# A change to a kernel

A Trainium2 kernel in raw Bass for eight cores. Each change is traced through the code before it is run; then its result is given, and at the end why.

## The inputs

From the reference program:

~~~python
kernel_name = 'mk_seq_preln_d1_jaxref_1024_f81518'
def setup_inputs(seed: int = 0):
    np.random.seed(seed)
    _w = jnp.asarray
    def _L0_attn_setup():
        import jax, jax.numpy as jnp
        import numpy as np
        EPS = 1e-08
        key = jax.random.key(seed)
        k0, k1, k2, k3 = jax.random.split(key, 4)
        B, S, D = (8, 2048, 1024)
        scale = 1.0 / np.sqrt(D)
        x = jax.random.normal(k0, (B, S, D), dtype=jnp.float32)
        Wq = jax.random.normal(k1, (D, D), dtype=jnp.float32) * scale
        Wk = jax.random.normal(k2, (D, D), dtype=jnp.float32) * scale
        Wv = jax.random.normal(k3, (D, D), dtype=jnp.float32) * scale
        return {'x': x, 'Wq': Wq, 'Wk': Wk, 'Wv': Wv}
    _L0_attn_in = _L0_attn_setup()
    def _L0_ffn_setup():
        import jax, jax.numpy as jnp
        import numpy as np
        BLOCK = 16
        _GRID = jnp.array([0.0, 0.5, 1.0, 1.5, 2.0, 3.0, 4.0, 6.0], dtype=jnp.float32)
        _MID = jnp.array([0.25, 0.75, 1.25, 1.75, 2.5, 3.5, 5.0], dtype=jnp.float32)
        def fp4_quant_dequant(x):
            shape = x.shape
            xb = x.reshape(shape[:-1] + (shape[-1] // BLOCK, BLOCK))
            scale = jnp.max(jnp.abs(xb), axis=-1, keepdims=True) / 6.0
            scale = jnp.maximum(scale, jnp.float32(1e-12))
            xn = xb / scale
            idx = jnp.searchsorted(_MID, jnp.abs(xn))
            q = _GRID[idx] * jnp.sign(xn) * scale
            return q.reshape(shape)
        def fp4_linear(x, w):
            xq = fp4_quant_dequant(x)
            wq = fp4_quant_dequant(w)
            return jnp.einsum('bsk,nk->bsn', xq, wq)
        key = jax.random.key(seed)
        k1, k2, k3, k4 = jax.random.split(key, 4)
        H, I = (1024, 2816)
        x = jax.random.normal(k1, (4, 4096, H), dtype=jnp.float32)
        w_gate = jax.random.normal(k2, (I, H), dtype=jnp.float32) * 0.02
        w_up = jax.random.normal(k3, (I, H), dtype=jnp.float32) * 0.02
        w_down = jax.random.normal(k4, (H, I), dtype=jnp.float32) * 0.02
        return {'x': x, 'w_gate': w_gate, 'w_up': w_up, 'w_down': w_down}
    _L0_ffn_in = _L0_ffn_setup()
    _d = {
        "L0_attn_x": _L0_attn_in["x"],
        "L0_attn_Wq": _L0_attn_in["Wq"],
        "L0_attn_Wk": _L0_attn_in["Wk"],
        "L0_attn_Wv": _L0_attn_in["Wv"],
        "L0_ffn_w_gate": _L0_ffn_in["w_gate"],
        "L0_ffn_w_up": _L0_ffn_in["w_up"],
        "L0_ffn_w_down": _L0_ffn_in["w_down"],
    }
    _x0 = _d["L0_attn_x"]
    _d["L0_attn_x"] = jax.random.normal(jax.random.fold_in(jax.random.key(seed), 1), (32, 2048, 1024), dtype=_x0.dtype)
    del _x0
    return _d
~~~

## The kernel

This version passes the check below. Parts that the changes do not touch are left out, as marked.

~~~python
import numpy as np
import ml_dtypes
import contextlib
import concourse.bass as bass
import concourse.mybir as mybir
from concourse.bass_utils import run_bass_kernel_spmd
dt = mybir.dt
F32, F16, I16 = dt.float32, dt.float16, dt.int16
ALU = mybir.AluOpType
ACT = mybir.ActivationFunctionType
AX = mybir.AxisListType
D = 1024
DFF = 2816
NCORES = 8
_c = np.float64(np.pi) / 512.0
PI_HI = float(np.float32(_c))
PI_LO = float(np.float32(_c - np.float64(np.float32(_c))))
SCALE_UP = 16384.0
ACT_CONSTS = [1e-8]
INV_N2 = 2.0 / 1024.0
_CONST_CACHE = {}
# ... lines 22 to 37 stand in the diff
    NT = nb * (seq // 128)
    NCH = seq // 128
    rows = nb * seq
    nc = bass.Bass("TRN2", target_bir_lowering=False)
    h_x = nc.dram_tensor("x", [rows, D], F32, kind="ExternalInput").ap()
    h_wq = nc.dram_tensor("wq", [D, D], F32, kind="ExternalInput").ap()
    h_wk = nc.dram_tensor("wk", [D, D], F32, kind="ExternalInput").ap()
    h_wv = nc.dram_tensor("wv", [D, D], F32, kind="ExternalInput").ap()
# ... lines 46 to 52 stand in the diff
    h_wuT = nc.dram_tensor("wuT", [128, 8 * DFF], F16, kind="Internal").ap()
    h_wdT = nc.dram_tensor("wdT", [128, 22 * D], F16, kind="Internal").ap()
    es = contextlib.ExitStack()
    SB = lambda n, s, d=F32: es.enter_context(nc.sbuf_tensor(n, s, d))
    SEM = lambda n: es.enter_context(nc.semaphore(n))
    cpool = SB("cpool", [128, len(ACT_CONSTS)])
    for i, v in enumerate(ACT_CONSTS):
        nc.const_aps.register(F32, v, cpool[:, i:i + 1])
    u16 = SB("u16", [128, 128], F16)
    r16 = SB("r16", [128, 128], F16)
    mhalf = SB("mhalf", [128, 1])
    NXA = 6
    NQ = 2
    stats = SB("stats", [128, 12])
# ... lines 67 to 77 stand in the diff
    rs2 = [SB(f"rs2_{r}", [128, 1]) for r in range(2)]
    nm2 = [SB(f"nm2_{r}", [128, 1]) for r in range(2)]
    xbm = SB("xbm", [128, 64])
    xsd = SB("xsd", [128, 64])
    xiv = SB("xiv", [128, 64])
    hbm = SB("hbm", [128, 64])
    hsd = SB("hsd", [128, 64])
    hiv = SB("hiv", [128, 64])
    PSA = [es.enter_context(nc.psum_tensor(f"psa{i}", [128, D], F32)) for i in range(3)]
# ... lines 87 to 100 stand in the diff
        fkq = [SA(f"fkq_{r}", [128, 2, D], F16) for r in range(2)]
        qraw = [SA(f"qraw_{i}", [128, D]) for i in range(2)]
        qn = SA("qn", [128, D], F16)
        q16 = [SA(f"q16_{i}", [128, D], F16) for i in range(2)]
# ... lines 105 to 111 stand in the diff
        uu = SA("uu", [128, 2, D])
        nn = SA("nn", [128, 2, 514], F16)
        kq = [SA(f"kq_{r}", [128, 2, D], F16) for r in range(2)]
        z_s = [SA(f"z_{r}", [128, D], F16) for r in range(2)]
        zx = SA("zx", [128, D], F16)
        wx = SA("wx", [128, D], F16)
        w_s = [SA(f"w_{r}", [128, D], F16) for r in range(2)]
        wT = [SA(f"wT_{r}", [128, 8, 128], F16) for r in range(2)]
    SB2 = SB
    WuT = SB2("wuT_sb", [128, 8 * DFF], F16)
    WdT = SB2("wdT_sb", [128, 22 * D], F16)
    NX = 5
    xr = [SB2(f"xr_{i}", [128, D]) for i in range(1, NX)]
    xr = [SB2("xr_0", [128, D])] + xr
    xf = SB2("xf", [128, D])
    xn = SB2("xn", [128, D], F16)
    xq = [SB2(f"xq_{r}", [128, D], F16) for r in range(2)]
    xqT = [SB2(f"xqT_{r}", [128, 8, 128], F16) for r in range(2)]
    sil = [SB2(f"sil_{i}", [128, 512]) for i in range(3)]
    hf = [SB2(f"hf_{m}", [128, 1024]) for m in range(3)]
    hn = SB2("hn", [128, 1024], F16)
    hq = [SB2(f"hq_{m}", [128, 1024], F16) for m in range(2)]
    hqT = [SB2(f"hqT_{r}", [128, 22, 128], F16) for r in range(2)]
    JCH = [(o, min(512, DFF - o)) for o in range(0, DFF, 512)]
    SEC = [(0, 1024), (1024, 1024), (2048, 768)]
    NJ = len(JCH)
    jobs = [("u", i, 0, D) for i in range(22)] + [("g", i, 0, D) for i in range(22)]
    for i in range(8):
        for off in range(0, DFF, D):
            jobs.append(("d", i, off, min(D, DFF - off)))
    NW = len(jobs)
    h_wsrc = {"g": h_wg, "u": h_wu, "d": h_wd}
    NQST = [sum(1 for j in range(r, NW, 2) if jobs[j][0] != "g") for r in range(2)]
    NPRE = 8
    def jobs_of(i):
        if i < 0:
            return list(range(NPRE))
        return [NPRE + i] if NPRE + i < NW else []
    PRO = NT - 3
# ... lines 151 to 163 stand in the diff
    s_un, s_z, s_w, s_x2 = map(SEM, ("un", "z", "w", "x2"))
# ... lines 165 to 170 stand in the diff
    s_wd = [SEM(f"wd{m}") for m in range(3)]
    s_xr = [SEM(f"xr{i}") for i in range(NX)]
    s_bn2, s_rs2, s_xf = map(SEM, ("bn2", "rs2", "xf"))
    s_xqz = SEM("xqz")
    s_xqT = [SEM(f"xqT{r}") for r in range(2)]
    s_hqT = [[SEM(f"hqT{r}{m}") for m in range(3)] for r in range(2)]
    s_gu, s_sil, s_h, s_hqz = map(SEM, ("gu", "sil", "h", "hqz"))
    s_dn, s_res = map(SEM, ("dn", "res"))
    s_out = [SEM(f"out{i}") for i in range(NX)]
    def b3(ap):
# ... lines 181 to 186 stand in the diff
        nbk = w // 16
        v.tensor_reduce(bm[:, 0:nbk], b3(src), AX.X, ALU.max,
                        apply_absolute_value=True).then_inc(sem, 1)
        v.wait_ge(sem, base + 1)
        v.tensor_scalar(sd[:, 0:nbk], bm[:, 0:nbk], SCALE_UP / 6.0, SCALE_UP * 1e-12,
                        ALU.mult, ALU.max).then_inc(sem, 1)
        v.wait_ge(sem, base + 2)
        v.reciprocal(iv[:, 0:nbk], sd[:, 0:nbk]).then_inc(sem, 1)
        v.wait_ge(sem, base + 3)
        v.tensor_tensor(b3(dst), b3(src), bc(iv[:, 0:nbk], nbk), ALU.mult).then_inc(sem, 1)
    def quant_bits(v, n16, sem, base):
        bits = n16.bitcast(I16)
        v.wait_ge(sem, base + 4)
        v.tensor_scalar(bits, bits, 255.0, None, ALU.add).then_inc(sem, 1)
        v.wait_ge(sem, base + 5)
        v.tensor_scalar(bits, bits, -512, None, ALU.bitwise_and).then_inc(sem, 1)
    def quant_b(v, n16, sd, dst, w, sem, base):
        nbk = w // 16
        quant_bits(v, n16, sem, base)
        v.wait_ge(sem, base + 6)
        v.tensor_tensor(b3(dst), b3(n16), bc(sd[:, 0:nbk], nbk), ALU.mult).then_inc(sem, 1)
    def row(t):
        return t * 128
    def xrload(sp, t):
        if t >= NX:
            sp.wait_ge(s_out[t % NX], 16 * (t // NX))
        sp.wait_ge(s_st[t % NXA], 16 * (t // NXA + 1))
# ... lines 214 to 219 left out
    def wu_load(g):
        for j, (o, w) in enumerate(JCH):
            g.dma_start(WuT[:, 8 * o:8 * (o + w)], h_wuT[:, 8 * o:8 * (o + w)]).then_inc(s_wu[j], 16)
    def wd_load(g):
        for m, (o, w) in enumerate(SEC):
# ... lines 225 to 241 left out
            hT(t, 2)
        for i in range(NX):
            n = len(range(i, NT, NX))
            if n:
                sp.wait_ge(s_out[i], 16 * n)
    def stats2(g, t):
        r = t % 2
        g.wait_ge(s_bn2, 3 * t + 3)
        if t >= 2:
            g.wait_ge(s_xf, t - 1)
        g.tensor_scalar(ve2[r][:], mv2[r][:, 1:2], 1e-5, None, ALU.add).then_inc(s_rs2, 1)
        g.wait_ge(s_rs2, 3 * t + 1)
        g.tensor_tensor(rs2[r][:], ve2[r][:], mhalf[:], ALU.pow).then_inc(s_rs2, 1)
        g.wait_ge(s_rs2, 3 * t + 2)
# ... lines 256 to 262 stand in the diff
            g.wait_ge(s_res, t + 1)
            g.dma_start(h_out[row(t):row(t) + 128, :], xr[t % NX][:]).then_inc(s_out[t % NX], 16)
        stats2(g, 1)
        xstore(g, NT - 1)
        g.wait_ge(s_inv, NT)
        for i in range(NXA):
            g.wait_ge(s_st[i], 16 * len(range(i, NT, NXA)))
        wd_load(g)
        for t in range(NT):
            if t >= 2:
                store(t - 2)
            if t + 2 < NT:
                stats2(g, t + 2)
        store(NT - 2)
        store(NT - 1)
    def xnorm(s, t):
        s.wait_ge(s_rs2, 3 * t + 3)
# ... lines 280 to 286 stand in the diff
        def silu(t, j):
            o, w = JCH[j]
            n = NJ * t + j
            s.wait_ge(s_gu, n + 1)
            if n >= 3:
                s.wait_ge(s_h, n - 2)
            s.activation(sil[n % 3][:, 0:w], PSF(n)[:, 0:w], ACT.Silu).then_inc(s_sil, 1)
        for t in range(NT):
            for j in range(NJ):
                silu(t, j)
                if j == 0 and t == 0:
                    xnorm(s, 1)
                if j == (4 if t == 0 else 2) and t + 2 < NT:
# ... lines 300 to 309 left out
    def xquant_a(v, t):
        v.wait_ge(s_xf, t + 1)
        if t >= 1:
            v.wait_ge(s_xqz, 7 * t)
        quant_a(v, xf[:], xbm, xsd, xiv, xn[:], D, s_xqz, 7 * t)
    def xquant_b(v, t):
        if t >= 2:
            v.wait_ge(s_xqT[t % 2], 16 * (t // 2))
        elif t == 0:
            for r in range(2):
                v.wait_ge(s_qT[r], 16 * len(range(r, NW, 2)))
        quant_b(v, xn[:], xsd, xq[t % 2][:], D, s_xqz, 7 * t)
    def inv_dst(t):
# ... lines 323 to 332 stand in the diff
            n = NJ * t + j
            m = j // 2
            v.wait_ge(s_sil, n + 1)
            if t >= 1:
                v.wait_ge(s_hqz, 7 * (3 * (t - 1) + m) + 4)
            v.tensor_tensor(hf[m][:, o - 1024 * m:o - 1024 * m + w], sil[n % 3][:, 0:w],
                            PSF(n)[:, 512:512 + w], ALU.mult).then_inc(s_h, 1)
        def hquant_a(t, m):
            o, w = SEC[m]
            n = 3 * t + m
            v.wait_ge(s_h, NJ * t + 2 * m + 2)
            if n >= 1:
                v.wait_ge(s_hqz, 7 * n)
            quant_a(v, hf[m][:, 0:w], hbm, hsd, hiv, hn[:, 0:w], w, s_hqz, 7 * n)
        def hquant_b(t, m):
            o, w = SEC[m]
            n = 3 * t + m
            if n >= 2:
                t2, m2 = divmod(n - 2, 3)
                v.wait_ge(s_hqT[t2 % 2][m2], 16 * (t2 // 2 + 1))
            quant_b(v, hn[:, 0:w], hsd, hq[n % 2][:, 0:w], w, s_hqz, 7 * n)
        def tail(t):
            v.wait_ge(s_dn, t + 1)
            v.tensor_tensor(xr[t % NX][:], xr[t % NX][:], PSD[:], ALU.add).then_inc(s_res, 1)
# ... lines 357 to 391 left out
            hquant_b(t, 1)
            hquant_a(t, 2)
            hquant_b(t, 2)
        tail(NT - 2)
        tail(NT - 1)
    def PSF(n):
        return PSA[(n + NT + 2) % 3]
    def gu(pe, t, j):
        o, w = JCH[j]
        n = NJ * t + j
        r = t % 2
        if j == 0:
            pe.wait_ge(s_xqT[r], 16 * (t // 2 + 1))
# ... lines 405 to 411 stand in the diff
            pe.wait_ge(s_h, n - 2)
        for kk in range(8):
            pe.matmul(PSF(n)[:, 0:w], xqT[r][:, kk, :],
                      WgT[:, kk * DFF + o: kk * DFF + o + w],
                      start=(kk == 0), stop=(kk == 7))
            mm = pe.matmul(PSF(n)[:, 512:512 + w], xqT[r][:, kk, :],
                           WuT[:, 8 * o + kk * w: 8 * o + (kk + 1) * w],
                           start=(kk == 0), stop=(kk == 7))
        mm.then_inc(s_gu, 1)
    def ffn_tensor(pe):
        def down(t):
            r = t % 2
            for m in range(3):
                pe.wait_ge(s_hqT[r][m], 16 * (t // 2 + 1))
                if t == 0:
                    pe.wait_ge(s_wd[m], 16)
# ... lines 428 to 434 stand in the diff
                                   WdT[:, gk * D + hh * 512: gk * D + (hh + 1) * 512],
                                   start=(gk == 0), stop=(gk == 21))
            mm.then_inc(s_dn, 1)
        for t in range(NT):
            for j in range(NJ):
                if t > 0 or j > 2:
                    gu(pe, t, j)
            if t >= 1:
                down(t - 1)
        down(NT - 1)
    block = es.enter_context(nc.Block())
    def sync(sp):
        def xload(t):
            i = t % NXA
            if t >= NXA:
                sp.wait_ge(s_st[i], 16 * (t // NXA))
            sp.dma_start(x_sb[i][:], h_x[row(t):row(t) + 128, :]).then_inc(s_x[i], 16)
        def xlT(t):
            r = t % 2
            sp.wait_ge(s_xln, t + 1)
            if t >= 2:
                sp.wait_ge(s_v, t - 1)
            sp.dma_start_transpose(xlnT[r][:], xln[r][:]).then_inc(s_xlT[r], 16)
        def wTr(t):
            r = t % 2
            sp.wait_ge(s_w, 4 * t + 4)
            if t >= 2:
                sp.wait_ge(s_inv, t - 1)
            sp.dma_start_transpose(wT[r][:], w_s[r][:]).then_inc(s_wT[r], 16)
# ... lines 464 to 476 stand in the diff
                if nst(j, r) > 0:
                    sp.wait_ge(s_qst[r], 16 * nst(j, r))
                dst = qT[r][:, 0:wid // 128, :]
            sp.dma_start_transpose(dst, q16[r][:, 0:wid]).then_inc(s_qT[r], 16)
        def qstore(j):
            m, i, off, wid = jobs[j]
            r = j % 2
            if m == "g":
                return
            sp.wait_ge(s_qT[r], 16 * (j // 2 + 1))
            if m == "u":
                o, w = JCH[i * 128 // 512]
                c = i * 128 - o
                dst = h_wuT[:, 8 * o:8 * (o + w)].rearrange("p (k n) -> p k n", k=8)[:, :, c:c + 128]
            else:
                k0 = off // 128
                dst = h_wdT.rearrange("p (k n) -> p k n", k=22)[:, k0:k0 + wid // 128,
# ... lines 494 to 518 stand in the diff
        sp.wait_ge(s_gpe, 24)
        prev = []
        for i in range(NT + 1):
            if i + 2 < NT:
                xload(i + 2)
            cur = jobs_of(i)
            for j in prev:
                qtrans(j)
            if i == PRO + 2:
                xqtr(sp, 0)
            if 1 <= i and i + 1 < NT:
                xlT(i + 1)
            for j in prev:
                qstore(j)
# ... lines 533 to 536 left out
            if i == NT:
                sp.wait_ge(s_v, NT)
                xrload(sp, 1)
                xrload(sp, 2)
            if i >= 1:
                wTr(i - 1)
            for j in cur:
                if j + 2 < NW:
                    qload(j + 2)
            prev = cur
        ffn_sync(sp)
    def gpsimd(g):
        for i, cv in enumerate(ACT_CONSTS):
# ... lines 550 to 572 stand in the diff
                            ALU.add).then_inc(s_ua, 1)
# ... lines 574 to 588 stand in the diff
                wu_load(g)
# ... lines 590 to 596 stand in the diff
                wq_scale(j)
            if i == PRO:
                stats2(g, 0)
        ffn_gpsimd(g)
    def scalar(s):
        def normx(t):
# ... lines 603 to 627 stand in the diff
            r = i % 2
            s.wait_ge(s_k, i + 1)
            if i >= 2:
                s.wait_ge(s_un, 2 * (i - 1))
            s.copy(fkq[r][:, 0, :], PSA[(4 * i) % 3][:]).then_inc(s_ek, 1)
            if 1 <= i and i + 1 < NT:
                normx(i + 1)
            s.wait_ge(s_q, i + 1)
            s.copy(fkq[r][:, 1, :], PSA[(4 * i + 1) % 3][:]).then_inc(s_eq, 1)
            s.wait_ge(s_ek, i + 1)
            s.wait_ge(s_eq, i + 1)
            if i >= 1:
                s.wait_ge(s_ch, 4 * i)
# ... lines 641 to 644 left out
            s.copy(fv[r][:], PSA[(4 * i + 2) % 3][:]).then_inc(s_ev, 1)
            u = uu[:, :, 0:513]
            s.wait_ge(s_ua, i + 1)
            s.activation(u, u, ACT.Ln).then_inc(s_ch, 1)
            s.wait_ge(s_ch, 4 * i + 1)
            s.activation(u, u, ACT.Exp, scale=0.5).then_inc(s_ch, 1)
            s.wait_ge(s_ch, 4 * i + 2)
            s.activation(u, u, ACT.Ln, bias=1e-8, scale=1.0).then_inc(s_ch, 1)
            s.wait_ge(s_ch, 4 * i + 3)
            if i >= 1:
                s.wait_ge(s_un, 2 * i)
            s.activation(nn[:, :, 0:513], u, ACT.Exp, scale=-1.0).then_inc(s_ch, 1)
            if i == PRO:
# ... lines 658 to 684 stand in the diff
            if t >= 1:
                v.wait_ge(s_rs, 4 * t)
            v.bn_stats(stats[:, 0:6], x_sb[i][:, 0:512]).then_inc(s_bn, 1)
# ... lines 688 to 700 stand in the diff
            r = t % 2
            v.wait_ge(s_ch, 4 * t + 4)
            if t >= 2:
                v.wait_ge(s_w, 4 * (t - 1))
            v.tensor_tensor(kq[r][:, :, 0:513], fkq[r][:, :, 0:513], nn[:, :, 0:513],
                            ALU.mult).then_inc(s_un, 1)
            v.tensor_tensor(kq[r][:, :, 513:1024], fkq[r][:, :, 513:1024], nn[:, :, 1:512],
                            ALU.mult).then_inc(s_un, 1)
        def half2(ap):
            return ap.rearrange("p (h f) -> p h f", h=2)
        def zmul(t):
            r = t % 2
            k_, f_, z_ = kq[r][:, 0, :], fv[r][:], z_s[r]
# ... lines 714 to 722 left out
            v.tensor_tensor(z_[:], k_, f_, ALU.mult).then_inc(s_z, 1)
            v.tensor_tensor(half2(zx[:]), half2(k_), half2(f_)[:, ::-1, :], ALU.mult).then_inc(s_z, 1)
            v.wait_ge(s_z, 4 * t + 1)
            v.tensor_tensor(z_[:, 1:512], z_[:, 1:512], z_[:, 513:1024], ALU.subtract).then_inc(s_z, 1)
            v.wait_ge(s_z, 4 * t + 3)
            v.tensor_tensor(z_[:, 513:1024], zx[:, 1:512], zx[:, 513:1024], ALU.add).then_inc(s_z, 1)
        def wmul(t):
            r = t % 2
            q_, w_ = kq[r][:, 1, :], w_s[r]
            v.wait_ge(s_cu, t + 1)
            if t >= 1:
                v.wait_ge(s_w, 4 * t)
            if t >= 2:
                v.wait_ge(s_wT[r], 16 * (t // 2))
            v.tensor_tensor(w_[:], PSD[:], q_, ALU.mult).then_inc(s_w, 1)
            v.tensor_tensor(half2(wx[:]), half2(PSD[:])[:, ::-1, :], half2(q_), ALU.mult).then_inc(s_w, 1)
            v.wait_ge(s_w, 4 * t + 1)
            v.tensor_tensor(w_[:, 1:512], w_[:, 1:512], w_[:, 513:1024], ALU.add).then_inc(s_w, 1)
# ... lines 741 to 758 stand in the diff
            if 1 <= i and i + 1 < NT:
                lnstat(i + 1)
            if i >= 1:
                unit(i - 1)
                zmul(i - 1)
            if i == NT:
                x2(v, NT - 2)
            js = jobs_of(i)
            for j in js:
                wq_a(j)
            if i >= 1:
                wmul(i - 1)
            for j in js:
                wq_b(j)
            if i == PRO:
                xstats(v, 0)
            if i == PRO + 1:
                xquant_a(v, 0)
                xquant_b(v, 0)
# ... lines 778 to 799 stand in the diff
            for kk in range(8):
                for hh in range(2):
                    mm = pe.matmul(
                        dst[:, hh * 512:(hh + 1) * 512], xlnT[r][:, kk, :],
                        G16[kn][:, kk * D + hh * 512: kk * D + (hh + 1) * 512],
                        start=(kk == 0), stop=(kk == 7))
            mm.then_inc(sem, 1)
        def cum(t):
            c = t % NCH
            r = t % 2
            pe.wait_ge(s_z, 4 * t + 4)
            if c == 0 and t >= 1:
                pe.wait_ge(s_w, 4 * t - 2)
            for hh in range(2):
                mm = pe.matmul(PSD[:, hh * 512:(hh + 1) * 512], u16[:],
                               z_s[r][:, hh * 512:(hh + 1) * 512],
                               start=(c == 0), stop=True, skip_group_check=True)
            mm.then_inc(s_cu, 1)
        def carry(t):
            c = t % NCH
            r = t % 2
            if c == NCH - 1:
                return
            pe.wait_ge(s_w, 4 * t + 2)
            for hh in range(2):
                mm = pe.matmul(PSD[:, hh * 512:(hh + 1) * 512], r16[:],
                               z_s[r][:, hh * 512:(hh + 1) * 512],
                               start=False, stop=True, skip_group_check=True)
            mm.then_inc(s_cr, 1)
        def inverse(t):
# ... lines 830 to 840 stand in the diff
        pe.wait_ge(s_g, 24)
        for i in range(NT):
            pe.wait_ge(s_xlT[i % 2], 16 * (i // 2 + 1))
# ... lines 844 to 863 stand in the diff
        gu(pe, 0, 1)
        gu(pe, 0, 2)
        inverse(NT - 1)
        ffn_tensor(pe)
    block.sync(sync)
    block.gpsimd(gpsimd)
    block.scalar(scalar)
    block.vector(vector)
    block.tensor(tensor)
    es.close()
    return nc
def kernel(L0_attn_x, L0_attn_Wq, L0_attn_Wk, L0_attn_Wv,
           L0_ffn_w_gate, L0_ffn_w_up, L0_ffn_w_down):
    x = np.ascontiguousarray(np.asarray(L0_attn_x, dtype=np.float32))
# ... lines 878 to 881 left out
    com = {
        "wq": np.ascontiguousarray(np.asarray(L0_attn_Wq, dtype=np.float32)),
        "wk": np.ascontiguousarray(np.asarray(L0_attn_Wk, dtype=np.float32)),
        "wv": np.ascontiguousarray(np.asarray(L0_attn_Wv, dtype=np.float32)),
        "wg": np.ascontiguousarray(np.asarray(L0_ffn_w_gate, dtype=np.float32)),
        "wu": np.ascontiguousarray(np.asarray(L0_ffn_w_up, dtype=np.float32)),
        "wd": np.ascontiguousarray(np.asarray(L0_ffn_w_down, dtype=np.float32)),
        "mf": cc["MF"], "u": cc["U"],
    }
    in_maps = []
    for c in range(NCORES):
        m = dict(com)
        m["x"] = np.ascontiguousarray(x[c * nb:(c + 1) * nb].reshape(nb * S, D))
        in_maps.append(m)
    res = run_bass_kernel_spmd(nc, in_maps, core_ids=list(range(NCORES)))
    out = np.concatenate(
        [np.asarray(r["out"], dtype=np.float32).reshape(nb, S, D)
         for r in res.results], axis=0)
    return out
~~~

## The check

Each version is built for the chip and then run in the instruction-level simulator with its race detector on. The run must end, and the outputs must be finite and agree with the reference within bounds. A version can fail by a data race, a semaphore race, a deadlock, NaN or inf, wrong values, a read of memory that it has not written, or a refusal by the build. The simulator fills memory that was never written with NaN and refuses most reads of bytes that still belong to an earlier tile. The race detector takes semaphore waits and drains, with what follows from them, as order. Queue order serves between TensorE's matmuls and transposes, except in the row-tile case below; on another engine it does not order a compute instruction's write after an earlier compute instruction's read, whatever the distance. It also counts as data races, when nothing orders them, two engines on one PSUM bank and 32-partition quadrant, reads included; two matmuls from different row tiles of one tiling mode into one bank and quadrant; and two Pool instructions in which different Q7 cores both read or both write the same 16 partitions, the cores being counted from each operand's start partition. A wait on an engine's compute instruction covers its earlier compute instructions. Most reads of SBUF or PSUM bytes last written under another tensor's name are refused, padding included.

## Change 1, to the kernel above

~~~diff
--- before.py
+++ after.py
@@ -22,16 +22,16 @@
 def host_consts():
     if _CONST_CACHE:
         return _CONST_CACHE
-    e = np.arange(1024, dtype=np.int64)
-    f = np.arange(513, dtype=np.int64)
-    ef = np.outer(e, f)
-    mc = ((256 - ef + 512) % 1024) - 512
-    ms = ((-ef + 512) % 1024) - 512
+    e = np.arange(512, dtype=np.int64)
+    f = np.concatenate([np.arange(0, 512, 2), np.arange(1, 512, 2)]).astype(np.int64)
+    fc = np.concatenate([f, [512]])
+    mc = ((256 - np.outer(e, fc) + 512) % 1024) - 512
+    ms = ((-np.outer(e, f[1:]) + 512) % 1024) - 512
     mc[mc == -512] = 0
     ms[ms == -512] = 0
-    MF = np.concatenate([mc, ms[:, 1:512]], axis=1).astype(np.int16)
+    MF = np.concatenate([mc, ms], axis=1).astype(np.int16)
     t = np.arange(128)
-    U = (t[:, None] <= t[None, :]).astype(np.float16)
+    U = ((t[:, None] <= t[None, :]) * (2.0 / 1024.0)).astype(np.float16)
     _CONST_CACHE.update(MF=MF, U=U)
     return _CONST_CACHE
 def build(nb, seq):
@@ -46,7 +46,7 @@
     h_wg = nc.dram_tensor("wg", [DFF, D], F32, kind="ExternalInput").ap()
     h_wu = nc.dram_tensor("wu", [DFF, D], F32, kind="ExternalInput").ap()
     h_wd = nc.dram_tensor("wd", [D, DFF], F32, kind="ExternalInput").ap()
-    h_mf = nc.dram_tensor("mf", [D, D], I16, kind="ExternalInput").ap()
+    h_mf = nc.dram_tensor("mf", [D // 2, D], I16, kind="ExternalInput").ap()
     h_u = nc.dram_tensor("u", [128, 128], F16, kind="ExternalInput").ap()
     h_out = nc.dram_tensor("out", [rows, D], F32, kind="ExternalOutput").ap()
     h_x2 = nc.dram_tensor("x2spill", [rows, D], F32, kind="Internal").ap()
@@ -67,11 +67,11 @@
     mv = SB("mv", [128, 2])
     vtmp = SB("vtmp", [128, 1])
     rsn = SB("rsn", [128, 1])
-    nmn = SB("nmn", [128, 1])
-    rp1 = SB("rp1", [128, 1])
+    nmn = SB("nmn", [128, NXA])
+    rp1 = SB("rp1", [128, NXA])
     qbm = SB("qbm", [128, 64])
     qinv = SB("qinv", [128, 64])
-    qsd = SB("qsd", [128, 64])
+    qsd = [SB(f"qsd_{r}", [128, 64]) for r in range(2)]
     st2 = [SB(f"st2_{r}", [128, 12]) for r in range(2)]
     mv2 = [SB(f"mv2_{r}", [128, 2]) for r in range(2)]
     ve2 = [SB(f"ve2_{r}", [128, 1]) for r in range(2)]
@@ -87,14 +87,17 @@
     PSD = es.enter_context(nc.psum_tensor("psd", [128, D], F32))
     with contextlib.ExitStack() as scope1:
         S1 = lambda n, s, d=F32: scope1.enter_context(nc.sbuf_tensor(n, s, d))
-        F16b = S1("f16b", [128, 8 * D], F16)
-        W16a = S1("w16a", [128, 8 * D], F16)
-        wraw = [S1(f"wraw_{i}", [128, D]) for i in range(3)]
+        F16b = S1("f16b", [128, 4 * D], F16)
+        We = [S1("we_0", [128, 4 * D], F16)]
+        Wo = [S1("wo_0", [128, 4 * D], F16)]
+        wf = [S1(f"wf_{i}", [128, 2, D]) for i in range(2)]
+        qnp = S1("qnp", [128, D], F16)
     WgT = SB("wgT", [128, 8 * DFF], F16)
     with contextlib.ExitStack() as scopeA:
         SA = lambda n, s, d=F32: scopeA.enter_context(nc.sbuf_tensor(n, s, d))
         G16 = {k: SA(f"g16_{k}", [128, 8 * D], F16) for k in "kqv"}
-        A16 = SA("a16", [128, 8 * D], F16)
+        A16 = SA("a16", [128, 8 * 512], F16)
+        wf.append(SA("wf_2", [128, 2, D]))
         x_sb = [SA(f"x_{i}", [128, D]) for i in range(NXA)]
         xln = [SA(f"xln_{r}", [128, D], F16) for r in range(2)]
         xlnT = [SA(f"xlnT_{r}", [128, 8, 128], F16) for r in range(2)]
@@ -105,7 +108,8 @@
         qT = [SA(f"qT_{i}", [128, 8, 128], F16) for i in range(2)]
         with contextlib.ExitStack() as scopeP:
             SP_ = lambda n, s, d=F32: scopeP.enter_context(nc.sbuf_tensor(n, s, d))
-            W16b = SP_("w16b", [128, 8 * D], F16)
+            We.append(SP_("we_1", [128, 4 * D], F16))
+            Wo.append(SP_("wo_1", [128, 4 * D], F16))
             angb = [SP_(f"angb_{r}", [128, D]) for r in range(2)]
             mfs = [SP_(f"mfs_{r}", [128, D], I16) for r in range(4)]
         fv = [SA(f"fv_{r}", [128, D], F16) for r in range(2)]
@@ -151,13 +155,13 @@
     assert NW - NPRE <= PRO - 1
     s_const, s_u, s_ang, s_sin = map(SEM, ("const", "u", "ang", "sin"))
     s_mf = [SEM(f"mf{i}") for i in range(4)]
-    s_wraw = [SEM(f"wraw{i}") for i in range(3)]
-    s_w16, s_gpe, s_g, s_r16 = map(SEM, ("w16", "gpe", "g", "r16"))
+    s_wf = [SEM(f"wf{i}") for i in range(3)]
+    s_we, s_wo, s_gpe, s_g, s_r16 = map(SEM, ("we", "wo", "gpe", "g", "r16"))
     s_aT = SEM("aT")
     s_a = SEM("a")
     s_x = [SEM(f"xld{i}") for i in range(NXA)]
     s_st = [SEM(f"st{i}") for i in range(NXA)]
-    s_bn, s_rs, s_xln, s_xa = map(SEM, ("bn", "rs", "xln", "xa"))
+    s_bn, s_rs, s_xln = map(SEM, ("bn", "rs", "xln"))
     s_xlT = [SEM(f"xlT{r}") for r in range(2)]
     s_k, s_q, s_v, s_cu, s_cr, s_inv = map(SEM, ("k", "q", "v", "cu", "cr", "inv"))
     s_ek, s_eq, s_ev, s_sq, s_ua, s_ch = map(SEM, ("ek", "eq", "ev", "sq", "ua", "ch"))
@@ -165,6 +169,7 @@
     s_wT = [SEM(f"wT{r}") for r in range(2)]
     s_qld = [SEM("qld0"), SEM("qld1")]
     s_qz = SEM("qz")
+    s_qs = SEM("qs")
     s_qT = [SEM("qT0"), SEM("qT1")]
     s_qst = [SEM("qst0"), SEM("qst1")]
     s_wu = [SEM(f"wu{j}") for j in range(NJ)]
@@ -181,6 +186,11 @@
         return ap.rearrange("p (b k) -> p b k", k=16)
     def bc(ap, n):
         return ap.unsqueeze(2).broadcast_to((128, n, 16))
+    def by_half(ap):
+        return ap.rearrange("p (h g f) -> p g h f", h=2, g=2)
+    QZ, QM = 6, 4
+    def qnb(j):
+        return qnp if j < NPRE and j % 2 == 1 else qn
     def nst(j, r):
         return sum(1 for i in range(r, j, 2) if jobs[i][0] != "g")
     def quant_a(v, src, bm, sd, iv, dst, w, sem, base):
@@ -256,7 +266,7 @@
         g.tensor_scalar(nm2[r][:], mv2[r][:, 0:1], rs2[r][:], -1.0, ALU.mult,
                         ALU.mult).then_inc(s_rs2, 1)
     def xstore(g, t):
-        g.wait_ge(s_x2, t + 1)
+        g.wait_ge(s_x2, 3 * t + 3)
         g.dma_start(h_x2[row(t):row(t) + 128, :], x_sb[t % NXA][:]).then_inc(s_st[t % NXA], 16)
     def ffn_gpsimd(g):
         def store(t):
@@ -280,7 +290,7 @@
         if t >= 1:
             s.wait_ge(s_xqz, 7 * (t - 1) + 4)
         else:
-            s.wait_ge(s_qz, 7 * NW)
+            s.wait_ge(s_qs, NW)
         s.activation(xf[:], xr[t % NX][:], ACT.Identity, bias=nm2[t % 2][:],
                      scale=rs2[t % 2][:]).then_inc(s_xf, 1)
     def ffn_scalar(s):
@@ -323,10 +333,20 @@
         return PSA[(4 * t + 11) % 3] if t < NT - 1 else PSD
     def x2(v, t):
         i = t % NXA
+        ev, od = inv_dst(t)[:, 0:512], inv_dst(t)[:, 512:1024]
+        x = x_sb[i]
+        x3 = x[:].rearrange("p (h n) -> p h n", h=2)
         v.wait_ge(s_inv, t + 1)
-        v.wait_ge(s_xa, t + 1)
-        v.scalar_tensor_tensor(x_sb[i][:], inv_dst(t)[:], INV_N2, x_sb[i][:], ALU.mult,
+        v.wait_ge(s_xln, t + 1)
+        v.wait_ge(s_rs, 4 * t + 4)
+        v.scalar_tensor_tensor(x3, x3, rp1[:, i:i + 1],
+                               ev.unsqueeze(1).broadcast_to((128, 2, 512)), ALU.mult,
                                ALU.add).then_inc(s_x2, 1)
+        v.wait_ge(s_x2, 3 * t + 1)
+        v.scalar_tensor_tensor(x[:, 0:512], x[:, 0:512], nmn[:, i:i + 1], od, ALU.add,
+                               ALU.add).then_inc(s_x2, 1)
+        v.scalar_tensor_tensor(x[:, 512:1024], x[:, 512:1024], nmn[:, i:i + 1], od, ALU.add,
+                               ALU.subtract).then_inc(s_x2, 1)
     def ffn_vector(v):
         def hmul(t, j):
             o, w = JCH[j]
@@ -405,7 +425,7 @@
         if t == 0:
             pe.wait_ge(s_wu[j], 16)
         if n < 2:
-            pe.wait_ge(s_x2, NT - 2 + n)
+            pe.wait_ge(s_x2, 3 * (NT - 2 + n))
         elif n == 2:
             pe.wait_ge(s_ev, NT)
         else:
@@ -428,7 +448,7 @@
             if t >= 1:
                 pe.wait_ge(s_res, t)
             else:
-                pe.wait_ge(s_x2, NT)
+                pe.wait_ge(s_x2, 3 * NT)
             for gk in range(22):
                 for hh in range(2):
                     mm = pe.matmul(PSD[:, hh * 512:(hh + 1) * 512], hqT[r][:, gk, :],
@@ -464,13 +484,13 @@
         def qload(j):
             m, i, off, wid = jobs[j]
             if j >= 2:
-                sp.wait_ge(s_qz, 7 * (j - 2) + 4)
+                sp.wait_ge(s_qz, QZ * (j - 2) + QM)
             sp.dma_start(qraw[j % 2][:, 0:wid],
                          h_wsrc[m][i * 128:(i + 1) * 128, off:off + wid]).then_inc(s_qld[j % 2], 16)
         def qtrans(j):
             m, i, off, wid = jobs[j]
             r = j % 2
-            sp.wait_ge(s_qz, 7 * j + 7)
+            sp.wait_ge(s_qs, j + 1)
             if m == "g":
                 dst = WgT[:].rearrange("p (k n) -> p k n", k=8)[:, :, i * 128:(i + 1) * 128]
             else:
@@ -494,25 +514,31 @@
                                                                 i * 128:(i + 1) * 128]
             sp.dma_start(dst, qT[r][:, 0:wid // 128, :]).then_inc(s_qst[r], 16)
         sp.dma_start(u16[:], h_u).then_inc(s_u, 16)
-        for ki, h_w in enumerate((h_wk, h_wq, h_wv)):
-            for ec in range(8):
-                i = ki * 8 + ec
-                if i >= 3:
-                    sp.wait_ge(s_w16, i - 2)
-                sp.dma_start(wraw[i % 3][:], h_w[ec * 128:(ec + 1) * 128, :]).then_inc(s_wraw[i % 3], 16)
-            if ki == 0:
-                xload(0)
-                xload(1)
-                sp.wait_ge(s_sin, 8)
-                for ec in range(8):
+        def wload(i):
+            ki, c = divmod(i, 4)
+            if i >= 3:
+                sp.wait_ge(s_wo, i - 2)
+            src = (h_wk, h_wq, h_wv)[ki].rearrange("(h e) d -> e h d", h=2)
+            sp.dma_start(wf[i % 3][:], src[c * 128:(c + 1) * 128, :, :]).then_inc(s_wf[i % 3], 16)
+        for i in range(4):
+            wload(i)
+        xload(0)
+        xload(1)
+        for j in range(NPRE):
+            wload(4 + j)
+            qload(j)
+            if j == 1:
+                sp.wait_ge(s_sin, 4)
+                for ec in range(4):
                     sp.dma_start_transpose(
                         A16[:].rearrange("p (k n) -> p k n", k=8)[:, :, ec * 128:(ec + 1) * 128],
                         F16b[:, ec * D:(ec + 1) * D]).then_inc(s_aT, 16)
-        qload(0)
-        qload(1)
+            if j >= 2:
+                qtrans(j - 2)
+                qstore(j - 2)
         xlT(0)
         xlT(1)
-        for j in range(NPRE):
+        for j in range(NPRE - 2, NPRE):
             qload(j + 2)
             qtrans(j)
             qstore(j)
@@ -550,23 +576,18 @@
             g.memset(cpool[:, i:i + 1], cv).then_inc(s_const, 1)
         g.memset(mhalf[:], -0.5).then_inc(s_const, 1)
         g.wait_ge(s_const, len(ACT_CONSTS) + 1)
-        def stats_xa(t):
+        def ln_scale(t):
             i = t % NXA
             g.wait_ge(s_bn, 3 * t + 3)
             if t >= 1:
                 g.wait_ge(s_xln, t)
-                g.wait_ge(s_xa, t)
             g.tensor_scalar(vtmp[:], mv[:, 1:2], 1e-5, None, ALU.add).then_inc(s_rs, 1)
             g.wait_ge(s_rs, 4 * t + 1)
             g.tensor_tensor(rsn[:], vtmp[:], mhalf[:], ALU.pow).then_inc(s_rs, 1)
             g.wait_ge(s_rs, 4 * t + 2)
-            g.tensor_scalar(nmn[:], mv[:, 0:1], rsn[:], -1.0, ALU.mult,
+            g.tensor_scalar(nmn[:, i:i + 1], mv[:, 0:1], rsn[:], -1.0, ALU.mult,
                             ALU.mult).then_inc(s_rs, 1)
-            g.tensor_scalar(rp1[:], rsn[:], 1.0, None, ALU.add).then_inc(s_rs, 1)
-            g.wait_ge(s_rs, 4 * t + 4)
-            g.wait_ge(s_xln, t + 1)
-            g.tensor_scalar(x_sb[i][:], x_sb[i][:], rp1[:], nmn[:], ALU.mult,
-                            ALU.add).then_inc(s_xa, 1)
+            g.tensor_scalar(rp1[:, i:i + 1], rsn[:], 1.0, None, ALU.add).then_inc(s_rs, 1)
         def usum(t):
             g.wait_ge(s_sq, t + 1)
             g.tensor_tensor(uu[:, :, 1:512], uu[:, :, 1:512], uu[:, :, 513:1024],
@@ -574,15 +595,17 @@
         def wq_scale(j):
             m, i, off, wid = jobs[j]
             nbk = wid // 16
-            g.wait_ge(s_qz, 7 * j + 6)
+            g.wait_ge(s_qz, QZ * j + QZ)
             if j >= 2:
                 g.wait_ge(s_qT[j % 2], 16 * (j // 2))
-            g.tensor_tensor(b3(q16[j % 2][:, 0:wid]), b3(qn[:, 0:wid]), bc(qsd[:, 0:nbk], nbk),
-                            ALU.mult).then_inc(s_qz, 1)
-        stats_xa(0)
-        stats_xa(1)
+            g.tensor_tensor(b3(q16[j % 2][:, 0:wid]), b3(qnb(j)[:, 0:wid]),
+                            bc(qsd[j % 2][:, 0:nbk], nbk), ALU.mult).then_inc(s_qs, 1)
         for j in jobs_of(-1):
             wq_scale(j)
+            if j == 0:
+                ln_scale(0)
+            if j == 2:
+                ln_scale(1)
         for i in range(NT + 2):
             if i == NT:
                 g.wait_ge(s_v, NT)
@@ -590,7 +613,7 @@
             if i >= 3:
                 xstore(g, i - 3)
             if 1 <= i and i + 1 < NT:
-                stats_xa(i + 1)
+                ln_scale(i + 1)
             if i < NT:
                 usum(i)
             for j in jobs_of(i):
@@ -603,25 +626,24 @@
             s.wait_ge(s_rs, 4 * t + 3)
             if t >= 2:
                 s.wait_ge(s_xlT[t % 2], 16 * (t // 2))
-            s.activation(xln[t % 2][:], x_sb[t % NXA][:], ACT.Identity, bias=nmn[:],
-                         scale=rsn[:]).then_inc(s_xln, 1)
+            s.activation(xln[t % 2][:], x_sb[t % NXA][:], ACT.Identity,
+                         bias=nmn[:, t % NXA:t % NXA + 1], scale=rsn[:]).then_inc(s_xln, 1)
         def evac_g(n):
             s.wait_ge(s_gpe, n + 1)
             kn, dc = "kqv"[n // 8], n % 8
-            s.copy(G16[kn][:, dc * D:(dc + 1) * D], PSA[n % 3][:]).then_inc(s_g, 1)
+            s.copy(by_half(G16[kn][:, dc * D:(dc + 1) * D]),
+                   PSA[n % 3][:].rearrange("p (g h f) -> p g h f", g=2, h=2)).then_inc(s_g, 1)
         for ec in range(4):
             s.dma_start(mfs[ec][:], h_mf[ec * 128:(ec + 1) * 128, :]).then_inc(s_mf[ec], 16)
         s.wait_ge(s_const, len(ACT_CONSTS) + 1)
-        for ec in range(8):
+        for ec in range(4):
             s.wait_ge(s_ang, 2 * ec + 2)
             s.activation(F16b[:, ec * D:(ec + 1) * D], angb[ec % 2][:], ACT.Sin).then_inc(s_sin, 1)
-            if ec + 4 < 8:
-                s.dma_start(mfs[ec][:], h_mf[(ec + 4) * 128:(ec + 5) * 128, :]).then_inc(s_mf[ec], 16)
         for n in range(24):
             evac_g(n)
+            if n == 7:
+                normx(0)
             if n == 11:
-                normx(0)
-            if n == 15:
                 normx(1)
         s.wait_ge(s_g, 24)
         for i in range(NT):
@@ -658,27 +680,28 @@
                 xnorm(s, 0)
         ffn_scalar(s)
     def vector(v):
-        def wcast(i):
-            ki, ec = i // 8, i % 8
-            W16 = W16b if ki == 1 else W16a
-            v.wait_ge(s_wraw[i % 3], 16 * (i // 3 + 1))
+        def wfold(i):
+            ki, c = divmod(i, 4)
+            r = ki % 2
+            v.wait_ge(s_wf[i % 3], 16 * (i // 3 + 1))
             if ki == 2:
                 v.wait_ge(s_gpe, 8)
-            v.tensor_copy(W16[:, ec * D:(ec + 1) * D], wraw[i % 3][:]).then_inc(s_w16, 1)
+            v.tensor_tensor(We[r][:, c * D:(c + 1) * D], wf[i % 3][:, 0, :], wf[i % 3][:, 1, :],
+                            ALU.add).then_inc(s_we, 1)
+            v.tensor_tensor(Wo[r][:, c * D:(c + 1) * D], wf[i % 3][:, 0, :], wf[i % 3][:, 1, :],
+                            ALU.subtract).then_inc(s_wo, 1)
         v.wait_ge(s_u, 16)
-        v.tensor_scalar(r16[:], u16[:], -1.0, 1.0, ALU.mult, ALU.add).then_inc(s_r16, 1)
-        for ec in range(8):
+        v.tensor_scalar(r16[:], u16[:], -1.0, INV_N2, ALU.mult, ALU.add).then_inc(s_r16, 1)
+        for ec in range(4):
             r = ec % 2
-            v.wait_ge(s_mf[ec % 4], 16 * (ec // 4 + 1))
+            v.wait_ge(s_mf[ec], 16)
             if ec >= 2:
                 v.wait_ge(s_sin, ec - 1)
-            v.tensor_scalar(angb[r][:], mfs[ec % 4][:], PI_HI, None, ALU.mult).then_inc(s_ang, 1)
+            v.tensor_scalar(angb[r][:], mfs[ec][:], PI_HI, None, ALU.mult).then_inc(s_ang, 1)
             v.wait_ge(s_ang, 2 * ec + 1)
-            v.scalar_tensor_tensor(angb[r][:], mfs[ec % 4][:], PI_LO, angb[r][:], ALU.mult,
+            v.scalar_tensor_tensor(angb[r][:], mfs[ec][:], PI_LO, angb[r][:], ALU.mult,
                                    ALU.add).then_inc(s_ang, 1)
-            wcast(ec)
-        for i in range(8, 16):
-            wcast(i)
+            wfold(ec)
         def lnstat(t):
             i = t % NXA
             v.wait_ge(s_x[i], 16 * (t // NXA + 1))
@@ -688,13 +711,42 @@
             v.bn_stats(stats[:, 6:12], x_sb[i][:, 512:1024]).then_inc(s_bn, 1)
             v.wait_ge(s_bn, 3 * t + 2)
             v.bn_aggr(mv[:], stats[:]).then_inc(s_bn, 1)
-        for i in range(16, 24):
-            if i == 16:
+        def wq_a(j):
+            m, i, off, wid = jobs[j]
+            nbk = wid // 16
+            src, sd, iv, dst = qraw[j % 2][:, 0:wid], qsd[j % 2], qinv, qnb(j)[:, 0:wid]
+            v.wait_ge(s_qld[j % 2], 16 * (j // 2 + 1))
+            if j >= 1:
+                v.wait_ge(s_qz, QZ * j)
+            if j >= NPRE:
+                v.wait_ge(s_qs, j)
+            elif j >= 2:
+                v.wait_ge(s_qs, j - 1)
+            v.tensor_reduce(qbm[:, 0:nbk], b3(src), AX.X, ALU.max,
+                            apply_absolute_value=True).then_inc(s_qz, 1)
+            v.wait_ge(s_qz, QZ * j + 1)
+            v.tensor_scalar(sd[:, 0:nbk], qbm[:, 0:nbk], SCALE_UP / 6.0, SCALE_UP * 1e-12,
+                            ALU.mult, ALU.max).then_inc(s_qz, 1)
+            v.wait_ge(s_qz, QZ * j + 2)
+            v.reciprocal(iv[:, 0:nbk], sd[:, 0:nbk]).then_inc(s_qz, 1)
+            v.wait_ge(s_qz, QZ * j + 3)
+            v.tensor_tensor(b3(dst), b3(src), bc(iv[:, 0:nbk], nbk), ALU.mult).then_inc(s_qz, 1)
+        def wq_b(j):
+            m, i, off, wid = jobs[j]
+            bits = qnb(j)[:, 0:wid].bitcast(I16)
+            v.wait_ge(s_qz, QZ * j + QM)
+            v.tensor_scalar(bits, bits, 255.0, None, ALU.add).then_inc(s_qz, 1)
+            v.wait_ge(s_qz, QZ * j + QM + 1)
+            v.tensor_scalar(bits, bits, -512, None, ALU.bitwise_and).then_inc(s_qz, 1)
+        for j in range(NPRE):
+            wfold(4 + j)
+            if j == 1:
                 lnstat(0)
-            if i == 22:
+            if j == 3:
                 lnstat(1)
-            wcast(i)
-        v.wait_ge(s_aT, 16 * 8)
+            wq_a(j)
+            wq_b(j)
+        v.wait_ge(s_aT, 16 * 4)
         A3 = A16[:].rearrange("p (k n) -> p k n", k=8)
         v.tensor_scalar(A3[0:1, 0:8:4, :], A3[0:1, 0:8:4, :], 0.5, None, ALU.mult).then_inc(s_a, 1)
         def unit(t):
@@ -741,18 +793,6 @@
             v.wait_ge(s_w, 4 * t + 3)
             v.tensor_tensor(w_[:, 513:1024], wx[:, 1:512], wx[:, 513:1024],
                             ALU.subtract).then_inc(s_w, 1)
-        def wq_a(j):
-            m, i, off, wid = jobs[j]
-            v.wait_ge(s_qld[j % 2], 16 * (j // 2 + 1))
-            if j >= 1:
-                v.wait_ge(s_qz, 7 * j)
-            quant_a(v, qraw[j % 2][:, 0:wid], qbm, qsd, qinv, qn[:, 0:wid], wid, s_qz, 7 * j)
-        def wq_b(j):
-            m, i, off, wid = jobs[j]
-            quant_bits(v, qn[:, 0:wid], s_qz, 7 * j)
-        for j in jobs_of(-1):
-            wq_a(j)
-            wq_b(j)
         for i in range(NT + 1):
             if i >= 3:
                 x2(v, i - 3)
@@ -778,22 +818,22 @@
         ffn_vector(v)
     def tensor(pe):
         for ki in range(3):
-            W16 = W16b if ki == 1 else W16a
+            we, wo = We[ki % 2], Wo[ki % 2]
             for dc in range(8):
                 n = 8 * ki + dc
                 if n >= 3:
                     pe.wait_ge(s_g, n - 2)
-                for ec in range(8):
+                for c in range(4):
                     if dc == 0:
-                        pe.wait_ge(s_w16, 8 * ki + ec + 1)
+                        pe.wait_ge(s_wo, 4 * ki + c + 1)
                         if ki == 0:
-                            pe.wait_ge(s_sin, ec + 1)
-                    for hh in range(2):
-                        mm = pe.matmul(
-                            PSA[n % 3][:, hh * 512:(hh + 1) * 512],
-                            W16[:, ec * D + dc * 128: ec * D + (dc + 1) * 128],
-                            F16b[:, ec * D + hh * 512: ec * D + (hh + 1) * 512],
-                            start=(ec == 0), stop=(ec == 7))
+                            pe.wait_ge(s_sin, c + 1)
+                    table = by_half(F16b[:, c * D:(c + 1) * D])
+                    pe.matmul(PSA[n % 3][:, 0:512], we[:, c * D + dc * 128:c * D + (dc + 1) * 128],
+                              table[:, 0], start=(c == 0), stop=(c == 3))
+                    mm = pe.matmul(PSA[n % 3][:, 512:1024],
+                                   wo[:, c * D + dc * 128:c * D + (dc + 1) * 128],
+                                   table[:, 1], start=(c == 0), stop=(c == 3))
                 mm.then_inc(s_gpe, 1)
         def proj(t, kn, dst, sem):
             r = t % 2
@@ -830,11 +870,11 @@
             r = t % 2
             pe.wait_ge(s_wT[r], 16 * (t // 2 + 1))
             dst = inv_dst(t)
-            for kk in range(8):
-                for hh in range(2):
+            for hh, blocks in enumerate(((0, 1, 4, 5), (2, 3, 6, 7))):
+                for kk in blocks:
                     mm = pe.matmul(dst[:, hh * 512:(hh + 1) * 512], wT[r][:, kk, :],
-                                   A16[:, kk * D + hh * 512: kk * D + (hh + 1) * 512],
-                                   start=(kk == 0), stop=(kk == 7))
+                                   A16[:, kk * 512:(kk + 1) * 512],
+                                   start=(kk == blocks[0]), stop=(kk == blocks[3]))
             mm.then_inc(s_inv, 1)
         pe.wait_ge(s_r16, 1)
         pe.wait_ge(s_a, 1)
@@ -844,20 +884,21 @@
             if i >= 1:
                 pe.wait_ge(s_eq, i)
             proj(i, "k", PSA[(4 * i) % 3], s_k)
+            if i >= 2:
+                carry(i - 2)
             if i >= 1:
                 pe.wait_ge(s_ev, i)
             proj(i, "q", PSA[(4 * i + 1) % 3], s_q)
             if i >= 3:
-                pe.wait_ge(s_x2, i - 2)
+                pe.wait_ge(s_x2, 3 * (i - 2))
             proj(i, "v", PSA[(4 * i + 2) % 3], s_v)
             if i >= 1:
                 cum(i - 1)
             if i >= 2:
                 pe.wait_ge(s_ek, i + 1)
                 inverse(i - 2)
-            if i >= 1:
-                carry(i - 1)
         gu(pe, 0, 0)
+        carry(NT - 2)
         pe.wait_ge(s_eq, NT)
         inverse(NT - 2)
         cum(NT - 1)
~~~

### Trace

1. The diff, hunk by hunk.
- Host tables: `MF` becomes [512,1024] with even, odd, 512, even, odd columns; `U` is scaled by 2/1024.
- Buffers: `nmn`, `rp1` get `NXA` columns; `qsd` two slots; `We`, `Wo`, `wf`, `qnp` replace `W16a/b`, `wraw`; `F16b`, `A16` halve.
- Semaphores: `s_wf`, `s_we`, `s_wo`, `s_qs` in; `s_w16`, `s_xa`, `s_wraw` out; `QZ=6`, `QM=4`; `s_x2` counts three per tile.
- `x2`: three fused ops with the LN residual inside.
- Sync prologue: `wload`, `qload`, `qtrans`, `qstore` interleaved.
- Pool: `ln_scale` loses the write to `x_sb`; `wq_scale` signals `s_qs`.
- ACT: permuted evacuation, `normx` at n=7 and 11.
- Vector: `wfold`, new `wq_a`, `wq_b`, prologue loop.
- PE: folded DFT, split inverse, later `carry`.

2. Is the fold algebra right? For e+512 the phase gains πf, so even f needs w[e]+w[e+512] and odd f the difference. Columns 0-255 hold even cosines, 256-511 odd, 512 is f=512, 513-767 are the 255 nonzero even sines, 768-1023 odd sines: 1024 in all. `by_half` with h=2, g=2 takes 0-255 and 512-767 for g=0, all even. `We` meets `table[:, 0]`, `Wo` meets `table[:, 1]`. `evac_g` reads PSUM as (g h f) and writes through `by_half`, which restores the order. Cosine column c in 1..511 and sine column 512+c share f[c], as `z_[:, 513:1024]` expects. Closed.

3. Inverse: `A16` block kk holds frequency columns 128kk onward. Blocks 0,1,4,5 are even and 2,3,6,7 odd. Each half is its own bank with `start` on its first block. Halving `A3[0:1, 0:8:4, :]` hits columns 0 and 512, the two unpaired frequencies. `x2` gives ev+od and ev-od; op order (x + nmn) - od is right. The factor 2/1024 sits in `u16`, and `r16 = -u + INV_N2` is its complement; 2^-9 is exact in fp16, and scaled sums are of order 0.1 to a few. Values agree.

4. Are the `x2` operands legal and ordered? Each op has one PSUM tensor input, the limit the Trainium skill's PSUM page gives for VectorE. `x_sb` is rewritten after `v.wait_ge(s_xln, t + 1)`; that activation waited on `s_rs`, behind `s_bn`, so bn_stats reads are covered as well. `s_rs, 4 * t + 4` covers `rp1` and `nmn`. Ops two and three wait for `3 * t + 1` and write disjoint halves. `xstore` waits 3t+3. PE's `3 * (i - 2)` equals completion of x2(i-3); for i=3 it is 3, for i=63 it is 183. Closed.

5. Pool reuse without the old waits: does `rsn` of t+1 overwrite a pending read by the `rp1` op of t? The write waits `s_rs, 4 * t + 1` with t+1, that is 4t+5, which needs all four increments of t. `s_xln` covers ACT's read. `vtmp`'s reader was covered by 4t+2. The slot of `nmn` for t was read by x2(t-6); `s_bn` 3t+3 comes from lnstat(t), behind x2(t-4) on Vector. `mv` is guarded by `s_rs, 4 * t`. All operands start at partition 0, so cores match. Closed.

6. Quantising. wq_a(j) gives four increments, wq_b two; 6j+4 frees `qraw`, 6j+6 releases Pool. In the prologue j=2 waits `s_qs` ≥1, so `qn` and `qsd[0]` of job 0 are free; j=7 waits 6, so `qnp` and `qsd[1]` of job 5 are free. j=8 waits 8, and j≥8 uses one `qn` with `s_qs, j`. `qbm`, `qinv` follow `QZ * j`. `q16` waits `s_qT` 16*(j//2). `qtrans` waits j+1. `xnorm` waits `s_qs` 68, which implies every `s_qz`. Closed.

7. Prologue deadlock? Sync: wload(3) needs `s_wo` 1; wload(4) needs 2; Vector's first loop produces 4 without later loads. Transposes need `s_sin` 4 only. Sync j=2 needs `s_qz` 4 and `s_qs` 1, from Vector j=0 and Pool scale(0). Pool then needs `s_bn` 3, which Vector j=1 gives after wfold(5), already loaded. ln_scale(1) sits after scale(2), needing lnstat(1) at Vector j=3 and `s_xln` 1 from ACT n=7. ACT n=7 needs `s_gpe` 8, only wfold 0-3. Vector j=3 and j=4 need `s_qs` 2 and 3, both before ln_scale(1). wfold(8) waits `s_gpe` 8. At sync j=5, qtrans(3) waits for scale(3), reachable. xlT(1) needs ACT n=11, thus `s_wo` 8. Last trips qload(8), qload(9) need 40 and 46 of the 48. No cycle.

8. Fold buffers. `wf[i%3]` reload waits `s_wo` i-2, Vector's second reader of i-3. `We[0]` is rewritten after `s_gpe` 8. PE waits only `s_wo`, but a wait covers the engine's earlier `s_we` op. Fine.

9. `carry(i-2)` now runs after the k projection. Does PSD still get it before cum(i-1)? Yes, in the same PE trip, and its `s_w` 4(i-2)+2 also frees PSD from wmul(i-2). At c==0 cum has its own wait. The final `carry(NT - 2)` precedes cum(NT-1). The wait needs cum(i-2), issued the trip before. `z_s` reuse: the guard lines in `zmul` are left out, but zmul(t) follows wmul(t-1), which waits cum(t-1), behind carry(t-2) on PE. Closed by `v.wait_ge(s_cu, t + 1)`.

10. Overlays. scope1: 3×8192 + 2×8192 + 2048 = 43008, under WgT's 45056, so scopeA is untouched. `A16`+`wf_2` = 16384 as before; `We_1`+`Wo_1` = 16384. All later addresses keep their relations. WgT writes start at job 22, after `s_gpe` 24, and its `s_qs` wait leads through Vector to `s_aT` 64. fv onto `we_1` follows ACT's `s_gpe` 24. WdT covers `wf_2` after `s_inv` NT.

11. Space. scopeA: 49152+16384+24576+4096+4096+8192+8192+2048+4096+4096 = 124928, plus 38920 for the tail = 163848; with WgT 208904. The FFN set is 160768, smaller. scopeP gives 157696, smaller. Base: u16, r16 512; thirteen 256-byte tables after adding one, eleven others counted before as qbm, qinv, two qsd and six FFN tables: the right count is ten, 2560.

12. Correction to step 11: base is 512 + 2560 + about 240 small bytes = 3312, total 212216. With 32-byte rounding the small ones take 672 and `nn` 24 more: 212672. The limit is about 212,800, so about 150 bytes remain. It closes unless the builder reserves more.

13. Operands: `table[:, 0]` is [128,2,256] against a [128,512] output, both 512 elements; the evacuation has three free dims. The Trainium skill does not state a shape-match rule; counts match.

14. Forecast: no fault was found. The riskiest access is the in-place `x2` on `x_sb`, closed by its `s_xln` and `s_rs` waits. What remains is the tight space and the three-dimensional moving operand. The version should pass.

Verdict before the run: it passes the check (chance of passing: 83 in 100).

### Result

The version passed the check. It also gave the right result on a Trainium2 chip.

## Why change 1 passed

A near version deadlocked:

~~~text
DeadlockException: Deadlock detected!
simulate(): machine quiescent with 5 timeline(s) still parked — deadlock:
  Core 0: PL waits for DVE, DVE waits for PL.
  Core 0: PL is stuck at I-1949 (EventSemaphore, just before kernel.py:584): bn (Sem130) is 3 and must be >= 6. DVE I-6527 (BNStats, kernel.py:708) would add 1, but comes 17 instructions after I-6510, where DVE is stuck; 188 more instructions would add to it.
  Core 0: DVE is stuck at I-6510 (EventSemaphore, just before kernel.py:723): qs (Sem156) is 0 and must be >= 1. PL I-1958 (TensorTensor, kernel.py:601) would add 1, but comes 9 instructions after I-1949, where PL is stuck; 67 more instructions would add to it.
[cut]
~~~

From that version to this one:

~~~diff
--- before.py
+++ after.py
@@ -601,8 +601,10 @@
             g.tensor_tensor(b3(q16[j % 2][:, 0:wid]), b3(qnb(j)[:, 0:wid]),
                             bc(qsd[j % 2][:, 0:nbk], nbk), ALU.mult).then_inc(s_qs, 1)
-        ln_scale(0)
-        ln_scale(1)
         for j in jobs_of(-1):
             wq_scale(j)
+            if j == 0:
+                ln_scale(0)
+            if j == 2:
+                ln_scale(1)
         for i in range(NT + 2):
             if i == NT:
~~~

The version holds where Pool and Vector feed each other in the prologue. In `wq_a`, Vector's job 2 waits `v.wait_ge(s_qs, j - 1)`, that is 1, so Pool must finish `wq_scale(0)` first. `lnstat(1)` comes later on Vector, at `j == 3`, and `ln_scale(1)` on Pool waits `s_bn` for 6.

The near version ran `ln_scale(0)` and `ln_scale(1)` ahead of every `wq_scale`. Its message shows the cycle: PL holds at `bn` 3, needing 6, while DVE holds at `qs` 0, needing 1. Each missing increment comes later on the other, stuck, engine.

The passing lines put `ln_scale(1)` under `if j == 2`, after `wq_scale(0)`, `wq_scale(1)` and `wq_scale(2)`. By then `s_qs` reaches 3, which meets Vector's waits of 1, 2 and 3 at jobs 2, 3 and 4, so `lnstat(1)` runs and `s_bn` reaches 6. Job 5 needs 4, from `wq_scale(3)`, which follows `ln_scale(1)`. That in turn needs `s_xln` 1, from `normx(0)` after eight G evacuations.

The deciding rule comes from the code and is confirmed by the message: each engine meets its waits in program order, so no engine may wait for an increment placed behind a wait of the other that only its own later instructions can meet.

The trace in hindsight. The forecast was right. Step 7 decided it: it traced `s_qs`, `s_bn` and `s_xln` through the prologue and found no cycle. Step 14 ranked the in-place `x2` highest; the near run points to the handshake of step 7.

False steps: step 11, "thirteen 256-byte tables" and "eleven others": ten exist, as the step itself ends by saying. Step 12, "about 240 small bytes": the recount is 256, so 3328 and 212232; its rounded 212672 is right.

The pass settles the space doubt of step 12 and the operand-shape doubt of step 13. Step 3's "order 0.1 to a few" was a guess. Step 9 met left-out lines in `zmul` but rested on the printed `s_cu` wait.

To carry over. When a prologue interleaves two engines that each wait on the other's counts, list both engines' waits and increments in program order and check that every awaited increment stands before the other engine's dependent wait.
